# A change to a kernel

A Trainium2 kernel in raw Bass. Each change is traced through the code before it is run; then its result is given, and at the end why.

## The inputs

The reference program's inputs, by name, type and shape:

~~~text
x: float32 [8, 512, 512]
ctx_1024: float32 [8, 77, 512]
L0_xattn_Wq: float32 [512, 512]
L0_xattn_bq: float32 [512]
L0_xattn_Wk: float32 [512, 512]
L0_xattn_bk: float32 [512]
L0_xattn_Wv: float32 [512, 512]
L0_xattn_bv: float32 [512]
L0_xattn_Wo: float32 [512, 512]
L0_xattn_bo: float32 [512]
L0_ffn_ln1_weight: float32 [512]
L0_ffn_ln1_bias: float32 [512]
L0_ffn_ln2_weight: float32 [512]
L0_ffn_ln2_bias: float32 [512]
L0_ffn_qkv_weight: float32 [768, 512]
L0_ffn_proj_weight: float32 [512, 512]
L0_ffn_router_weight: float32 [512, 8]
L0_ffn_moe_w1: float32 [8, 512, 1024]
L0_ffn_moe_w2: float32 [8, 1024, 512]
~~~

## The kernel

This version passes the check below. Parts that the changes do not touch are left out, as marked.

~~~python
from contextlib import ExitStack
import concourse.bass as bass
from concourse import mybir
F32 = mybir.dt.float32
F32R = mybir.dt.float32r
I32 = mybir.dt.int32
F16 = mybir.dt.float16
ALU = mybir.AluOpType
ACT = mybir.ActivationFunctionType
X = mybir.AxisListType.X
P = 128
S = 8
L = 512
D = 512
KT = D // P
H = 16
DH = D // H
SK = 77
NKV = 4
# ... lines 20 to 22 left out
NT = S * NC
N = S * L
E = 8
# ... lines 26 to 29 left out
NBLK = E * BPE
GB = 2
GPE = BPE // GB
# ... lines 33 to 36 left out
TB = 32
FX = 7
# ... lines 39 to 66 left out
def need(engine, sem, value):
    if not isinstance(value, int) or value > 0:
        engine.wait_ge(sem, value)
def need_apart(engine, *waits):
    waits = [(sem, v if isinstance(v, int) else engine.to_reg(v)) for sem, v in waits]
    if not all(isinstance(v, int) for _, v in waits):
# ... lines 73 to 77 left out
def build(nc, a, out):
    x2d = a["x"].rearrange("b l d -> (b l) d")
# ... lines 80 to 83 left out
    with whole:
# ... lines 85 to 109 left out
        with main:
            build_main(nc, a, x2d, mid, out2d, z2d, small, logits, tops, choice, rows, weights, groups, keeper(main), sem)
# ... lines 112 to 114 left out
LP = 4
FF = LP + 10
STEPS = NT + FF + 6
EARLY_LOW = FF + 1
KEY_BANKS = (6, 7, 0, 1, 2, 3, 4, 5)
# ... lines 120 to 128 stand in the diff
    return i - lag if 0 <= i - lag < NT else None
# ... lines 130 to 142 stand in the diff
    return [job for job in jobs if job[1] is not None]
def own_bank(kind, t, j):
    if kind == "q":
# ... lines 146 to 152 stand in the diff
def psum_plan():
    place, ousted, user, turn = {}, {}, [None] * 8, [0, 3]
    def take(job, banks):
        place[job] = banks[0]
# ... lines 157 to 159 left out
    for n in range(8):
        take(("key", n, 0), [KEY_BANKS[n]])
# ... lines 162 to 165 left out
        for kind, t, j, half in psum_jobs(i):
# ... lines 167 to 174 left out
def build_main(nc, a, x2d, mid, out2d, z2d, small, logits, tops, choice, row_table, weights, groups, sb, sem):
    ident, ln1w, ln1b, ln2w, ln2b, bq, bk, mask, blocks, tmask = (
        small[n] for n in ("ident", "ln1w", "ln1b", "ln2w", "ln2b", "bq", "bk", "mask", "blocks", "tmask"))
    wr = small["wr"].rearrange("p (k e) -> p k e", e=E)
    wq = [sb("wq_hi", [P, KT, D], F32R), sb("wq_lo", [P, KT, D], F32R)]
    wo = [sb("wo_hi", [P, KT, D], F32R), sb("wo_lo", [P, KT, D], F32R)]
    kT = sb("kT", [P, KT, S * SK])
    va = sb("va", [SK, S, H, DH])
    bo = sb("bo", [P, D])
    xa = sb("xa", [P, 3, D])
    xc = sb("xc", [P, 2, D])
    xT = [sb("xT_hi", [P, KT, 2 * P], F32R), sb("xT_lo", [P, KT, 2 * P], F32R)]
    qT = sb("qT", [P, KT, 2 * P])
    pr = sb("pr", [P, 2, 4, 4, SK])
    pT = sb("pT", [SK, 4, 4, P])
# ... lines 190 to 195 stand in the diff
    expo = sb("expo", [P, 2])
    fx = sb("fx", [P, FX, D])
# ... lines 198 to 200 left out
    shared_space = sb("ctx_then_block", [P, KT * S * SK + KT * D])
# ... lines 202 to 211 left out
    cT = part(0, [KT, S * SK])
    rv = part(KT * S * SK, [KT, D])
# ... lines 214 to 216 left out
    hq, kbd = part(3072, [NKV, P]), part(3584, [NKV, 4, TB])
    vn = part(4096, [2, P])
    vbd = sb("vbd", [P, NKV, 4, DH])
    stage = fx[:, FX - 1, :]
    bv = vbd[:, :, :, :].rearrange("p g j d -> p (g j d)")
    rk = h1[:, :, 0:D]
    rpj = h1[:, :, 0:D]
    rq = fx[:, 0:4, :]
    rqkv = fx[:, 0:6, :].rearrange("p a d -> p (a d)").rearrange("p (k n) -> p k n", k=KT)
# ... lines 226 to 238 left out
    with main_psum:
        ps = main_psum.enter_context(nc.psum_tensor("main_ps", [P, 8, 512], F32))
        small_in, wv_in, wq_in, wo_in, qkv_in, pj_in, bias_in, tok_in = (
            sem(n) for n in ("small_in", "wv_in", "wq_in", "wo_in", "qkv_in", "pj_in", "bias_in", "tok_in"))
        keys_in = [sem(f"keys_in{k}") for k in range(KT)]
        xa_in = [sem(f"xa_in{n}") for n in range(3)]
        xc_in = [sem(f"xc_in{n}") for n in range(2)]
        fx_in = [sem(f"fx_in{n}") for n in range(FX)]
# ... lines 247 to 253 stand in the diff
                 "o2_mm ao_done a_hi a_lo pj_mm h0_done h1_done stat_h rstd_h z2_done base_done z2t_mm y2_done "
                 "lg_mm lg_evac cleared dve_link pool_link "
# ... lines 256 to 258 left out
        va_in = [sem(f"va_in{b}") for b in range(VB)]
        place, ousted = psum_plan()
        read_out = {
# ... lines 262 to 265 left out
            "s": lambda t, j: (s["shifted"], 2 * t + 2),
            "pv": lambda t, j: (s["o_lo"], t + 1), "z2t": lambda t, j: (s["y2_done"], 4 * t + 4),
            "pj": lambda t, j: (s["h1_done"], t + 1), "p2t": lambda t, j: (s["p2t_evac"], t + 1),
            "qkv": lambda t, j: (s["k_turned" if j else "q_turned"], t + 1),
            "lg": lambda t, j: (s["lg_evac"], t + 1), "wo": lambda t, j: (s["x2_done"], t + 1),
        }
        def bank(kind, t, j=0):
# ... lines 273 to 279 stand in the diff
            first = (f // 8) * P + (f % 8) * 16 + 4 * j
            return dram.rearrange("(s l) d -> s l d", l=L)[:, first:first + 4, :]
# ... lines 282 to 285 left out
        def split_matmuls(pe, dst, lhs, rhs):
            for k in range(KT):
                for n, (l, r) in enumerate(PASSES):
                    last = pe.matmul(dst, lhs(l, k), rhs(r, k), start=k == 0 and n == 0,
                                     stop=k == KT - 1 and n == 2)
            return last
        def parts(ap):
            return ap.rearrange("p (k n) -> p k n", k=KT)
        def value_rows(b):
            found = []
            for seq in range(S):
                first, end = max(seq * SK, P * b), min((seq + 1) * SK, P * (b + 1))
                if first < end:
                    found.append((seq, first - P * b, first - seq * SK, end - first))
            return found
        def weight_piece(i):
            n = i - 3
# ... lines 303 to 310 stand in the diff
        def _(sp):
            def load_x(t):
                need(sp, s["xt_mm"], t - 2)
                sp.dma_start(xa[:, t % 3, :], x2d[row0(t):row0(t) + P, :]).then_inc(xa_in[t % 3], 16)
            for k in range(KT):
                sp.dma_start(cT[:, k, :], a["ctx_columns"][:, k, :]).then_inc(keys_in[k], 16)
                sp.dma_start(rk[:, k, :], a["wk_rows"][:, k, :]).then_inc(keys_in[k], 16)
# ... lines 318 to 323 left out
            sp.dma_start(rv, a["wv_rows"]).then_inc(wv_in, 16)
            sp.dma_start(ro, a["wo_rows"]).then_inc(wo_in, 16)
            sp.wait_ge(s["wq_lo"], 1)
            sp.dma_start(rqkv, a["qkv_rows"]).then_inc(qkv_in, 16)
            sp.wait_ge(s["key_mm"], 8)
            sp.dma_start(rpj, a["proj_rows"]).then_inc(pj_in, 16)
# ... lines 330 to 345 stand in the diff
                    for j in range(4):
                        sp.dma_start(block_rows(z2d, f, j), h1[TB * j:TB * (j + 1), f % 4, :])\
# ... lines 348 to 355 left out
                if t is not None:
                    sp.wait_ge(s["x2_done"], t + 1)
                    sp.dma_start(mid[row0(t):row0(t) + P, :], x2[:, t % 2, :]).then_inc(x2_out[t % 2], 16)
# ... lines 359 to 381 left out
        def _(pool):
# ... lines 383 to 410 left out
            for i in range(STEPS):
# ... lines 412 to 428 left out
                if i == 2:
                    pool.wait_ge(s["wo_hi"], 1)
                    pool.tensor_tensor(wo[1][:, :, :], ro, wo[0][:, :, :].bitcast(F32), ALU.subtract)\
                        .then_inc(s["wo_lo"], 1)
                f = tile(i, FF)
                if f is not None:
                    pool.wait_ge(s["z_hi"], f + 1)
                    need(pool, s["qkv_mm"], 2 * (f - 1))
# ... lines 437 to 443 stand in the diff
                    shape = [P, NKV, 4, DH]
                    pool.tensor_tensor(vbd[:, :, :, :],
                                       bc(vn[:, f % 2, :].rearrange("p (g d) -> p g d", g=NKV), 2, shape),
                                       blocks.unsqueeze(1).unsqueeze(3).to_broadcast(shape), ALU.mult)\
                        .then_inc(s["v_spread"], 1)
                t = tile(i, LP)
                if t is not None:
                    pool.wait_ge(bias_in, 32)
                    pool.wait_ge(xc_in[t % 2], 16 * (t // 2 + 1))
                    pool.tensor_tensor(xc[:, t % 2, :], xc[:, t % 2, :], bo[:, :], ALU.add).then_inc(s["bias_x"], 1)
# ... lines 454 to 483 left out
                if piece is not None:
                    n, raw, halves, _ = piece
                    pool.wait_ge(s["piece_hi"], n + 1)
                    pool.tensor_tensor(halves[1], raw, halves[0].bitcast(F32), ALU.subtract).then_inc(s["piece_lo"], 1)
                if i == 11:
                    pool.wait_ge(s["val_mm"], VB)
                    pool.memset(kbd, 0.0).then_inc(s["cleared"], 1)
                if i == LATE:
                    pool.wait_ge(s["x2_done"], NT)
                    pool.memset(groups["xg"][:, :, :, :], 0.0).then_inc(s["xg_cleared"], 1)
                for j in FIRST_PIECES.get(i - 1, ()):
                    if j < 6:
                        weights["low"](pool, 0, 0, j)
            pool.wait_ge(s["xg_cleared"], 1)
        @block.scalar
        def _(act):
            def norm_x(t):
# ... lines 501 to 506 stand in the diff
            act.activation(wq[0][:, :, :], rq, ACT.Copy).then_inc(s["wq_hi"], 1)
            def exponentials(i):
                t = tile(i, 2)
                if t is not None:
                    for half in range(2):
# ... lines 512 to 517 stand in the diff
                    act.wait_ge(s["pv_mm"], t + 1)
                    need(act, s["wo_mm"], t)
                    act.activation(oT[0][:, :, :], parts(bank("pv", t)), ACT.Copy).then_inc(s["o_hi"], 1)
            act.dma_start(x2[0:TB, 0, 0:P], a["token_sel"]).then_inc(tok_in, 16)
            act.dma_start(x2[0:TB, 1, :], a["token_mask"]).then_inc(tok_in, 16)
# ... lines 523 to 534 stand in the diff
                    act.activation(token_mask[:, :], x2[0:TB, 1, :], ACT.Copy).then_inc(s["tok_done"], 1)
                    act.wait_ge(wo_in, 16)
                    act.activation(wo[0][:, :, :], ro, ACT.Copy).then_inc(s["wo_hi"], 1)
                t = tile(i, LP)
                if t is not None:
                    for j in range(4):
                        act.wait_ge(s["pt_mm"], 4 * t + j + 1)
                        need(act, s["pv_mm"], t)
# ... lines 543 to 548 stand in the diff
                if f is not None:
                    act.wait_ge(s["p2t_mm"], f + 1)
                    need(act, s["o2_mm"], f)
                    act.activation(p2T, parts(bank("p2t", f)), ACT.Copy).then_inc(s["p2t_evac"], 1)
                if i % 2 == 0 and tile(i, 2) is not None:
                    t = tile(i, 2)
                    act.wait_ge(small_in, 16)
                    for m in range(KT):
                        if m % 2 == 0:
                            act.wait_ge(s["q_mm"], t + m // 2 + 1)
# ... lines 559 to 562 left out
                if f is not None:
# ... lines 564 to 566 left out
                    for k in range(KT):
                        act.activation(y[:, k, :], bank("zt", f)[:, k * P:(k + 1) * P], ACT.Identity,
                                       bias=ln1b[:, k:k + 1], scale=ln1w[:, k:k + 1]).then_inc(s["y_done"], 1)
                    act.wait_ge(s["y_done"], 4 * f + 4)
                    need(act, s["qkv_mm"], 2 * (f - 1))
                    act.activation(zT[f % 2][0][:, :, :], y, ACT.Copy).then_inc(s["z_hi"], 1)
# ... lines 573 to 576 left out
                if f is not None:
# ... lines 578 to 580 left out
                    need(act, s["piece_lo"], 8)
                    act.activation(h1[:, f % 4, 0:D], fx[:, f % FX, :], ACT.Identity, bias=shift[:, f % 8:f % 8 + 1],
                                   scale=rf[:, f % 8, 1:2]).then_inc(s["h0_done"], 1)
                f = tile(i, FF + 2)
                if f is not None:
                    act.wait_ge(s["s2_sub"], f + 1)
                    act.activation(p2, p2, ACT.Exp, scale=SCALE).then_inc(s["exp2"], 1)
                f = tile(i, FF + 3)
                if f is not None:
                    act.wait_ge(s["ao_done"], f + 1)
                    need(act, s["pj_mm"], f)
                    act.activation(aT[0][:, :, :], parts(ao), ACT.Copy).then_inc(s["a_hi"], 1)
# ... lines 593 to 597 left out
                if f is not None:
                    act.wait_ge(s["lg_mm"], f + 1)
                    act.activation(logits[:, f, :], bank("lg", f)[:, 0:E], ACT.Copy).then_inc(s["lg_evac"], 1)
                f = tile(i, FF + 1)
# ... lines 602 to 608 stand in the diff
                f = tile(i, FF + 4)
                if f is not None:
                    act.wait_ge(s["z2t_mm"], f + 1)
                    need(act, s["lg_mm"], f)
                    for k in range(KT):
                        act.activation(y2[:, k, :], bank("z2t", f)[:, k * P:(k + 1) * P], ACT.Identity,
                                       bias=ln2b[:, k:k + 1], scale=ln2w[:, k:k + 1]).then_inc(s["y2_done"], 1)
# ... lines 616 to 636 left out
        def _(dve):
# ... lines 638 to 643 left out
            def stats_x(t):
                dve.wait_ge(xa_in[t % 3], 16 * (t // 3 + 1))
                need(dve, s["stat_x"], t)
                need(dve, s["rstd_x"], t - 1)
                stats(xa[:, t % 3, :], bnx, mvx[:, t % 2, :]).then_inc(s["stat_x"], 1)
# ... lines 649 to 651 left out
            def choose(a, b, third):
                shape = [P, b - a, E]
                ranked = bc(ranks, 1, shape)
                some = equal[:, 0:b - a, :]
                left = rest[:, a:b, :]
                def at_top(k, src):
                    return dve.tensor_tensor(some, src, tops[:, a:b, k:k + 1].to_broadcast(shape), ALU.is_equal)
                def lowest(k):
                    chained(dve.tensor_tensor(some, some, ranked, ALU.mult))
                    chained(dve.tensor_reduce(first[:, k, a:b], some, X, ALU.max))
                def mark(k):
                    return dve.tensor_tensor(hot[:, k, a:b, :], bc(first[:, k, a:b], 2, shape), ranked, ALU.is_equal)
                if third in (0, None):
                    dve.wait_ge(s["consts_done"], 1)
                    chained(at_top(0, logits[:, a:b, :]))
                    lowest(0)
                if third in (1, None):
                    chained(mark(0))
                    chained(dve.scalar_tensor_tensor(left, hot[:, 0, a:b, :], HUGE, logits[:, a:b, :], ALU.mult, ALU.add))
                    chained(at_top(1, left))
                if third in (2, None):
                    lowest(1)
                    chained(mark(1))
                    dve.tensor_tensor(choice["both"][:, a:b, :], hot[:, 0, a:b, :], hot[:, 1, a:b, :], ALU.add)\
                       .then_inc(s["counted"], 1)
# ... lines 677 to 685 left out
                dve.tensor_tensor(choice["both"][:, t, :], hot[:, 0, t, :], hot[:, 1, t, :], ALU.add)\
# ... lines 687 to 719 left out
            def write_rows():
                table = ps[:, place["table", 0, 0], 0:NBLK]
                empty, negative, token = (choice[c] for c in ("empty", "negative", "token"))
                dve.wait_ge(s["tabled"], 2 * NT // BATCH)
                dve.tensor_scalar(negative, table, 0.0, N / 2.0 - 1, ALU.is_lt, ALU.add)
                chained(dve.tensor_scalar(empty, table, 0.0, 2.0 * N - (N / 2.0 - 1), ALU.is_equal, ALU.mult))
# ... lines 726 to 733 stand in the diff
            def take_keys(first, end):
                for n in range(first, end):
                    m, h = divmod(n, 2)
                    dve.wait_ge(s["key_mm"], n + 1)
                    dve.tensor_scalar(kT[:, m, h * HC:(h + 1) * HC], bank("key", n)[:, 0:HC], bk[:, m:m + 1], None,
                                      ALU.add).then_inc(s["key_done"], 1)
            def low_attended(i):
                t = tile(i, LP + 1)
                if t is not None:
                    dve.wait_ge(s["o_hi"], t + 1)
                    dve.tensor_tensor(oT[1][:, :, :], parts(bank("pv", t)), oT[0][:, :, :].bitcast(F32),
                                      ALU.subtract).then_inc(s["o_lo"], 1)
# ... lines 746 to 750 left out
                    dve.tensor_tensor(xT[1][:, :, half], parts(bank("xt", t)), xT[0][:, :, half].bitcast(F32),
                                      ALU.subtract).then_inc(s["xt_lo"], 1)
            take_keys(0, 6)
            def norm_z(i):
                f = tile(i, FF - 1)
                if f is not None:
                    dve.wait_ge(s["rstd_f"], f + 1)
                    dve.wait_ge(s["val_mm"], VB)
                    need(dve, s["zt_mm"], f)
                    dve.tensor_scalar(z, fx[:, f % FX, :], mvf[:, f % 2, 0:1], rf[:, f % 8, 0:1],
                                      ALU.subtract, ALU.mult).then_inc(s["z_done"], 1)
# ... lines 762 to 767 left out
            for i in range(STEPS):
                if i == 2:
                    take_keys(6, 8)
                if i == 0 or i > EARLY_LOW + 1:
# ... lines 772 to 782 stand in the diff
                    dve.wait_ge(s["pj_mm"], f + 1)
                    dve.tensor_tensor(h1[:, f % 4, 0:D], bank("pj", f), h1[:, f % 4, 0:D], ALU.add)\
# ... lines 785 to 788 left out
                if t is not None and i > EARLY_LOW:
                    stats_x(t)
                t = tile(i, LP + 1)
                if t is not None:
                    dve.wait_ge(s["wo_mm"], t + 1)
                    dve.wait_ge(s["bias_x"], t + 1)
                    dve.wait_ge(s["tok_done"], 1)
                    need(dve, x2_out[t % 2], 16 * (t // 2))
                    dve.tensor_tensor(x2[:, t % 2, :], bank("wo", t), xc[:, t % 2, :], ALU.add)\
                       .then_inc(s["x2_done"], 1)
# ... lines 799 to 801 left out
                if f is not None:
                    dve.wait_ge(s["s2_mm"], f + 1)
                    scores = bank("s2", f).rearrange("p (b k) -> p b k", b=16)
                    need(dve, s["p2t_mm"], f)
                    if i <= LATE:
# ... lines 807 to 809 left out
                f = tile(i, FF + 3)
                if f is not None:
# ... lines 812 to 819 stand in the diff
                        dve.wait_ge(va_in[b - 1], 16 * len(value_rows(b - 1)))
                    n = min(P, S * SK - P * b)
                    dve.tensor_tensor(stage[0:n, :], bank("val", b)[0:n, :], bv[0:n, :], ALU.add)\
                       .then_inc(s["val_done"], 1)
                t = tile(i, 2)
                if t is not None:
                    dve.wait_ge(s["s_mm"], t + 1)
                    dve.wait_ge(s["wo_lo"], 1)
# ... lines 828 to 834 left out
                if f is not None:
                    dve.wait_ge(s["a_hi"], f + 1)
                    dve.tensor_tensor(aT[1][:, :, :], parts(ao), aT[0][:, :, :].bitcast(F32),
                                      ALU.subtract).then_inc(s["a_lo"], 1)
                if t is not None:
                    need(dve, s["pt_mm"], 4 * (t - 1))
                    for half in range(2):
                        if i <= FF and half == (0 if t < S else 1):
                            sooner(i + 1)
                        dve.tensor_tensor(pr[:, t % 2, 2 * half:2 * half + 2, :, :],
                                          scores[:, 2 * half:2 * half + 2, :, :],
                                          bc(nm[:, 8 * half:8 * half + 8].rearrange("p (b g) -> p b g", b=2), 3,
                                             [P, 2, 4, SK]), ALU.add).then_inc(s["shifted"], 1)
                f = tile(i, FF + 4)
                if f is not None:
                    dve.wait_ge(s["rstd_h"], f + 1)
# ... lines 851 to 856 stand in the diff
                    need(dve, s["shared2"], f - 1)
                    chained(dve.tensor_reduce(den2[:, :], p2, X, ALU.add))
# ... lines 859 to 869 stand in the diff
                                               bank("qkv", f, 1)[rows, 0:P].rearrange("p (g d) -> p g d", g=NKV))
                    k_turn.then_inc(s["k_turned"], 1)
# ... lines 872 to 875 left out
                if f is not None:
                    dve.wait_ge(s["lg_evac"], f + 1)
                    chained(dve.max(tops[:, f, :], logits[:, f, :]))
                    need(dve, s["gap_exp"], f - 1)
# ... lines 880 to 885 stand in the diff
                    later(i + 1)
                t = tile(i, -1)
                if t is not None and 0 < i <= EARLY_LOW:
                    stats_x(t)
# ... lines 890 to 907 left out
        def _(pe):
            def transposes(kind, t, src):
                bank_free(pe, kind, t)
                for k in range(KT):
                    last = pe.transpose(bank(kind, t)[:, k * P:(k + 1) * P], src[:, k * P:(k + 1) * P], ident)
                return last
# ... lines 914 to 919 stand in the diff
                if a == 0:
                    bank_free(pe, "place", 0)
                pe.wait_ge(s["counted"], batches)
                for f in range(a, b):
# ... lines 924 to 926 left out
                        pe.matmul(places[:, f + 1:NT, :], same_seq, bc(both, 1, [P, NT - 1 - f, E]), start=False,
                                  stop=False)
# ... lines 929 to 945 stand in the diff
                if tp is not None:
                    for b in range(4):
                        pe.wait_ge(s["shared"], 2 * tp + b // 2 + 1)
                        bank_free(pe, "pt", tp, b)
                        for g in range(4):
                            last = pe.transpose(bank("pt", tp, b)[0:SK, g * P:(g + 1) * P], pr[:, tp % 2, b, g, :],
                                                ident)
                        last.then_inc(s["pt_mm"], 1)
# ... lines 954 to 959 stand in the diff
                    for j in range(2):
                        bank_free(pe, "q", tq, j)
                        for m in range(2):
                            cols = slice((2 * j + m) * P, (2 * j + m + 1) * P)
                            last = split_matmuls(pe, bank("q", tq, j)[:, m * 256:(m + 1) * 256],
                                                 lambda h, k: wq[h][:, k, cols], lambda h, k: xT[h][:, k, :])
                        last.then_inc(s["q_mm"], 1)
# ... lines 967 to 975 left out
                if fs is not None:
# ... lines 977 to 982 left out
                    for g in range(NKV):
                        last = pe.matmul(bank("s2", fs)[:, g * P:(g + 1) * P], hq[:, g, :],
                                         kbd[:, g, :, :].rearrange("p j k -> p (j k)"),
                                         start=i <= LATE, stop=i <= LATE or g == NKV - 1)
                    last.then_inc(s["s2_mm"], 1)
                if fo is not None:
                    pe.wait_ge(s["p2t_evac"], fo + 1)
                    pe.wait_ge(s["v_spread"], fo + 1)
                    bank_free(pe, "o2", fo)
                    for g in range(NKV):
                        last = pe.matmul(bank("o2", fo)[:, g * P:(g + 1) * P], p2T[:, g, :],
                                         vbd[:, g, :, :].rearrange("p j d -> p (j d)"), start=True, stop=True)
# ... lines 995 to 1009 stand in the diff
                    bank_free(pe, "s", tq)
                    for g in range(4):
                        for b in range(4):
                            rows = slice(b * DH, (b + 1) * DH)
                            last = pe.matmul(ps[:, b, g * SK:(g + 1) * SK],
                                             qT[rows, g, (tq % 2) * P:(tq % 2 + 1) * P],
                                             kT[rows, g, (tq % S) * SK:(tq % S + 1) * SK], start=True, stop=True)
                    last.then_inc(s["s_mm"], 1)
                if fq is not None:
                    pe.wait_ge(s["piece_lo"], 8)
# ... lines 1020 to 1023 left out
                for k in range(KT):
                    if fq is not None:
                        for n, (l, r) in enumerate(PASSES):
                            last = pe.matmul(bank("qkv", fq, 0), zT[fq % 2][l][:, k, :], wqkv[r][:, k, 0:D],
# ... lines 1028 to 1030 left out
                    if fr is not None:
                        pe.wait_ge(s["y2_done"], 4 * fr + k + 1)
                        last = pe.matmul(bank("lg", fr)[:, 0:E], y2[:, k, :], wr[:, k, :], start=k == 0,
# ... lines 1034 to 1043 left out
                if tp is not None:
# ... lines 1045 to 1049 left out
                    for g in range(4):
                        for b in range(4):
                            last = pe.matmul(bank("pv", tp)[b * DH:(b + 1) * DH, g * P:(g + 1) * P],
# ... lines 1053 to 1062 left out
            for b in range(2 * NT // BATCH):
                pe.wait_ge(s["hots"], b + 1)
                for n in range(BATCH):
                    last = pe.matmul(ps[:, place["table", 0, 0], 0:NBLK], choice["hot_row"][:, b % 2, :, n],
# ... lines 1067 to 1083 left out
CH = 8
PER = 2 * GPE
TURN = (2, 3, 1, 4, 0)
def table_col(g, b):
    e, turn = divmod(g.s, GPE)
    at = At(g.c, g.off - turn + TURN[turn], PER)
    return at.count(GB, b)
def expert_weights(a, sb, sem):
# ... lines 1092 to 1100 left out
    def weights_free(engine, c, p, j):
        if isinstance(c, int) and c == 0:
            return
        last = At(c, GPE * p - GPE - 1, PER)
# ... lines 1105 to 1125 left out
    def low(pool, c, p, j):
        n = At(c, CH * p + j, 2 * CH)
        pool.wait_ge(s["w_hi"], n.count(1, 1))
        weights_free(pool, c, p, j)
        pool.tensor_tensor(weight_piece(p, 1, j), raw[:, j % 2, :],
                           weight_piece(p, 0, j).bitcast(F32), ALU.subtract).then_inc(s["w_lo"], 1)
    return {"w1": w1, "w2": w2, "load": load, "high": high, "low": low, "counts": s}
def build_experts(nc, out2d, z2d, small, rows_table, weights, groups, sb, sem):
    ident, ln2w, ln2b = small["ident"], small["ln2w"], small["ln2b"]
    w1, w2, load, high, low = (weights[n] for n in ("w1", "w2", "load", "high", "low"))
# ... lines 1136 to 1139 left out
    xT = [[sb(f"gT_{p}{h}", [P, KT, GB * P], F32R) for h in range(2)] for p in range(2)]
# ... lines 1141 to 1143 left out
    W = GB * P
    with ExitStack() as st:
        pT = st.enter_context(nc.psum_tensor("gather_ps", [P, GB, 512], F32))
        pH = st.enter_context(nc.psum_tensor("hidden_ps", [P, 4, 512], F32))
        pY = st.enter_context(nc.psum_tensor("expert_ps", [P, GB, 512], F32))
# ... lines 1149 to 1167 left out
        def _(sp):
# ... lines 1169 to 1174 left out
        def weights_free(engine, c, p, j):
            if isinstance(c, int) and c == 0:
                return
            last = At(c, GPE * p - GPE - 1, PER)
# ... lines 1179 to 1182 left out
        def split_pieces(c, i):
# ... lines 1184 to 1186 left out
            at = (0, 2, 4, 6, 7, 8)
            return [(c, p, j) for j in range(at[g], at[g + 1])]
        @block.gpsimd
        def _(pool):
# ... lines 1191 to 1195 left out
            def step(c, i):
# ... lines 1197 to 1211 left out
                if g.within(NG):
                    need(pool, scattered[GB - 1], g.count(16))
                    for k in range(GB):
                        need_apart(pool, (s["summed"], g.count(GB, k + 1)))
# ... lines 1216 to 1221 stand in the diff
            for k in range(GB):
                pool.wait_ge(scattered[k], 16 * NG)
        @block.scalar
        def _(act):
# ... lines 1226 to 1245 left out
        def _(dve):
# ... lines 1247 to 1283 left out
        def _(pe):
            def turn_rows(c, i):
                g = At(c, i - 4, PER)
                if g.within(NG):
                    need(pe, s["yk_done"], g.count(KT))
                    for k in range(GB):
                        pe.wait_ge(gathered[g.s % 2][k], g.turns(2, 16, 16))
                        for m in range(KT):
                            last = pe.transpose(pT[:, k, m * P:(m + 1) * P], xg[:, g.s % 2, k, m * P:(m + 1) * P],
# ... lines 1293 to 1296 left out
            def step(c, i):
                g = At(c, i - 6, PER)
                if g.within(NG):
# ... lines 1300 to 1304 left out
                    with pe.If(row < N):
                        for q in range(4):
                            need(pe, s["gelu"], g.count(4, q - 3))
                            for f in range(2):
                                cols = slice((2 * q + f) * P, (2 * q + f + 1) * P)
                                for k in range(KT):
                                    if q == 0 and f == 0:
                                        pe.wait_ge(s["xt_lo"], g.count(KT, k + 1))
                                    for n, (l, r) in enumerate(PASSES):
                                        last = pe.matmul(pH[:, q, f * W:(f + 1) * W], w1[p][l][:, k, cols],
# ... lines 1315 to 1328 left out
                if g.within(NG):
# ... lines 1330 to 1335 left out
                    with pe.If(row < N):
                        for k in range(GB):
                            need(pe, s["summed"], g.count(GB, k - 1))
                            for f in range(FT):
                                for n, (l, r) in enumerate(PASSES):
                                    last = pe.matmul(pY[:, k, :], hT[par][l][:, f, k * P:(k + 1) * P],
# ... lines 1342 to 1352 left out
def constants(np):
# ... lines 1354 to 1357 left out
    place = block * 4 + pos
# ... lines 1359 to 1403 left out
~~~

## The check

Each version is built for the chip and then run in the instruction-level simulator with its race detector on. The run must end, and the outputs must be finite and agree with the reference within bounds. A version can fail by a data race, a semaphore race, a deadlock, NaN or inf, wrong values, a read of memory that it has not written, or a refusal by the build. The simulator fills memory that was never written with NaN and refuses most reads of bytes that still belong to an earlier tile.

## Change 1, to the kernel above

~~~diff
--- before.py
+++ after.py
@@ -120,9 +120,11 @@
 LATE = NT + LP + 2
 FIRST_PIECES = {LATE: (0,), LATE + 2: (1,), LATE + 4: (2,), LATE + 6: (3,), LATE + 7: (4,), LATE + 8: (5,),
                 LATE + 9: (6,), LATE + 10: (7,)}
-LATE_LOW = {LATE + 11: 6, LATE + 12: 7}
+LATE_LOW = {LATE + 11: 6}
 VB = -(-S * SK // P)
-CHOICES = {STEPS - 7: (0, 26, 0), STEPS - 6: (0, 26, 1), STEPS - 5: (0, 26, 2), STEPS - 2: (26, 31, None)}
+VALUES = {2: ((0, 0), (1, 2)), 3: ((2, 2),), 4: ((3, -1), (4, 2))}
+VALUE_BANKS = (4, 5, 4, 6, 5)
+CHOICES = {STEPS - 7: (0, 26, 0), STEPS - 6: (0, 26, 1), STEPS - 5: (0, 26, 2), STEPS - 3: (26, 31, None)}
 COUNTS = {STEPS - 4: (0, 9, 1), STEPS - 3: (9, 18, 1), STEPS - 2: (18, 26, 1), STEPS - 1: (26, 31, 2)}
 PASSES = ((0, 0), (0, 1), (1, 0))
 def tile(i, lag):
@@ -130,13 +132,15 @@
 def psum_jobs(i):
     tx, tq, tp, tw = tile(i, 1), tile(i, 2), tile(i, LP), tile(i, LP + 1)
     fz, fq, fs, fo, ft, fr = (tile(i, FF + n) for n in range(6))
-    jobs = [("xt", tx, 0, 1)] + [("pt", tp, j, 0) for j in range(4)] + [("p2t", fo, 0, 0)]
+    def values(stage):
+        return [("val", b, 0, 1) for b, at in VALUES.get(i, ()) if at == stage]
+    jobs = values(-1) + [("xt", tx, 0, 1)] + [("pt", tp, j, 0) for j in range(4)] + [("p2t", fo, 0, 0)]
+    jobs += values(0)
     if i % 2 == 0:
         jobs += [("q", tq, 0, 0), ("q", tq, 1, 0)]
     jobs += [("wo", tw, 0, 1), ("zt", fz, 0, 0)] if i == FF + 1 else [("zt", fz, 0, 0), ("wo", tw, 0, 1)]
     jobs += [("s2", fs, 0, 1), ("o2", fo, 0, 1)]
-    if 0 <= i - 2 < VB:
-        jobs += [("val", i - 2, 0, 1)]
+    jobs += values(2)
     jobs += [("s", tq, 0, 0), ("qkv", fq, 0, 1),
              ("lg", fr, 0, 1), ("qkv", fq, 1, 1)]
     jobs += [("z2t", ft, 0, 1), ("pv", tp, 0, 1), ("pj", fo, 0, 1)]
@@ -146,7 +150,9 @@
         return j
     if kind == "zt":
         return 2
-    if kind in ("pt", "val"):
+    if kind == "val":
+        return VALUE_BANKS[t]
+    if kind == "pt":
         return 4 + j % 2
     odd = {"xt": t, "pv": t + LP - 1, "wo": t + LP + 1}[kind] % 2
     return 6 + odd
@@ -190,6 +196,7 @@
     oT = [sb("oT_hi", [P, KT, P], F32R), sb("oT_lo", [P, KT, P], F32R)]
     x2 = sb("x2", [P, 2, D])
     wqkv = [sb("wqkv_hi", [P, KT, QKV], F32R), sb("wqkv_lo", [P, KT, QKV], F32R)]
+    cTh = [w[:, :, 0:S * SK] for w in wqkv]
     wpj = [sb("wpj_hi", [P, KT, D], F32R), sb("wpj_lo", [P, KT, D], F32R)]
     token_sel = sb("token_sel", [TB, P], F32R)
     token_mask = sb("token_mask", [TB, 16 * TB], F32R)
@@ -247,7 +254,7 @@
         x2_out = [sem(f"x2_out{n}") for n in range(2)]
         z2_out = [sem(f"z2_out{n}") for n in range(4)]
         base_out = [sem(f"base_out{n}") for n in range(FX)]
-        names = ("tok_done key_mm key_done val_mm val_done wq_hi wq_lo wo_hi wo_lo piece_hi piece_lo "
+        names = ("tok_done key_hi key_lo key_mm key_done val_mm val_done wq_hi wq_lo wo_hi wo_lo piece_hi piece_lo "
                  "stat_x rstd_x normed_x xt_mm xt_hi xt_lo q_mm q_evac s_mm shifted exp_done rec_done shared pt_mm "
                  "pt_evac pv_mm o_hi o_lo wo_mm bias_x x2_done stat_f rstd_f shift_f z_done zt_mm y_done z_hi z_lo "
                  "qkv_mm q_turned k_turned v_kept v_spread s2_mm s2_sub exp2 rec2_done shared2 p2t_mm p2t_evac "
@@ -273,7 +280,10 @@
             return ps[:, place[kind, t, j], :]
         def bank_free(pe, kind, t, j=0):
             for old, t_old, j_old in ousted[kind, t, j]:
-                pe.wait_ge(*read_out[old](t_old, j_old))
+                if old == "s" and place[kind, t, j] < 2:
+                    pe.wait_ge(s["shifted"], 2 * t_old + 1)
+                else:
+                    pe.wait_ge(*read_out[old](t_old, j_old))
         def row0(t):
             return (t % S) * L + (t // S) * P
         def block_rows(dram, f, j):
@@ -303,8 +313,8 @@
             if not 0 <= n < 8:
                 return None
             if n < 4:
-                return n, rqkv[:, n, :], [w[:, n, :] for w in wqkv], qkv_in
-            return n, rpj[:, n - 4, :], [w[:, n - 4, :] for w in wpj], pj_in
+                return n, rpj[:, n, :], [w[:, n, :] for w in wpj], pj_in
+            return n, rqkv[:, n - 4, :], [w[:, n - 4, :] for w in wqkv], qkv_in
         HC = S * SK // 2
         block = main_psum.enter_context(nc.Block())
         @block.sync
@@ -330,16 +340,15 @@
             for i in range(STEPS):
                 if 0 < i < NT - 2:
                     load_x(i + 2)
-                b = i - 3
-                if 0 <= b < VB:
+                t = tile(i, LP)
+                if t is not None:
+                    need(sp, s["x2_done"], t - 1)
+                    sp.dma_start(xc[:, t % 2, :], x2d[row0(t):row0(t) + P, :]).then_inc(xc_in[t % 2], 16)
+                for b, _ in VALUES.get(i - 1, ()):
                     sp.wait_ge(s["val_done"], b + 1)
                     for seq, row, key, n in value_rows(b):
                         sp.dma_start(va[key:key + n, seq, :, :].rearrange("p h d -> p (h d)"), stage[row:row + n, :])\
                           .then_inc(va_in[b], 16)
-                t = tile(i, LP)
-                if t is not None:
-                    need(sp, s["x2_done"], t - 1)
-                    sp.dma_start(xc[:, t % 2, :], x2d[row0(t):row0(t) + P, :]).then_inc(xc_in[t % 2], 16)
                 f = tile(i, FF + 6)
                 if f is not None:
                     sp.wait_ge(s["weighed"], f + 1)
@@ -437,7 +446,7 @@
                     pool.tensor_tensor(zT[f % 2][1][:, :, :], y, zT[f % 2][0][:, :, :].bitcast(F32), ALU.subtract)\
                         .then_inc(s["z_lo"], 1)
                 f = tile(i, FF + 2)
-                if f is not None:
+                if f is not None and f + FF + 1 <= LATE:
                     pool.wait_ge(s["v_kept"], f + 1)
                     pool.wait_ge(s["val_done"], VB)
                     need(pool, s["o2_mm"], f)
@@ -501,6 +510,10 @@
                 act.wait_ge(s["rstd_x"], t + 1)
                 act.activation(xa[:, t % 3, :], xa[:, t % 3, :], ACT.Identity, bias=shift_x[:, t % 2:t % 2 + 1],
                                scale=rx[:, t % 2:t % 2 + 1]).then_inc(s["normed_x"], 1)
+            for k in range(KT):
+                act.wait_ge(keys_in[k], 32)
+                act.activation(cTh[0][:, k, :], cT[:, k, :], ACT.Copy)
+                act.activation(wpj[0][:, k, :], rk[:, k, :], ACT.Copy).then_inc(s["key_hi"], 1)
             for t in range(2):
                 norm_x(t)
             act.wait_ge(wq_in, 16)
@@ -512,6 +525,13 @@
                         act.wait_ge(s["shifted"], 2 * t + half + 1)
                         shares = pr[:, t % 2, 2 * half:2 * half + 2, :, :]
                         act.activation(shares, shares, ACT.Exp, scale=SCALE).then_inc(s["exp_done"], 1)
+            def normed_high(i):
+                t = tile(i, 1)
+                if t is not None:
+                    act.wait_ge(s["xt_mm"], t + 1)
+                    need(act, s["q_mm"], 2 * (t // 2))
+                    act.activation(xT[0][:, :, (t % 2) * P:(t % 2 + 1) * P], parts(bank("xt", t)), ACT.Copy)\
+                        .then_inc(s["xt_hi"], 1)
             def high_halves(i):
                 t = tile(i, LP)
                 if t is not None:
@@ -523,12 +543,9 @@
             act.dma_start(bv, a["L0_xattn_bv"].partition_broadcast(P)).then_inc(bias_in, 16)
             act.dma_start(bo[:, :], a["L0_xattn_bo"].partition_broadcast(P)).then_inc(bias_in, 16)
             for i in range(STEPS):
-                t = tile(i, 1)
-                if t is not None:
-                    act.wait_ge(s["xt_mm"], t + 1)
-                    need(act, s["q_mm"], 2 * (t // 2))
-                    act.activation(xT[0][:, :, (t % 2) * P:(t % 2 + 1) * P], parts(bank("xt", t)), ACT.Copy)\
-                        .then_inc(s["xt_hi"], 1)
+                turned_first = i % 2 == 1 and LP <= i <= FF
+                if not turned_first:
+                    normed_high(i)
                 if i == 2:
                     act.wait_ge(tok_in, 32)
                     act.activation(token_sel[:, :], x2[0:TB, 0, 0:P], ACT.Copy)
@@ -543,6 +560,8 @@
                         act.activation(pT[:, j, :, :],
                                        bank("pt", t, j)[0:SK, :].rearrange("p (g n) -> p g n", g=4),
                                        ACT.Copy).then_inc(s["pt_evac"], 1)
+                if turned_first:
+                    normed_high(i)
                 if 0 < i <= FF:
                     exponentials(i - 1)
                 f = tile(i, FF + 3)
@@ -602,7 +621,15 @@
                 if f is not None:
                     act.wait_ge(s["qkv_mm"], 2 * f + 2)
                     need(act, s["v_spread"], f - 1)
-                    act.activation(vn[:, f % 2, :], bank("qkv", f, 1)[:, P:2 * P], ACT.Copy).then_inc(s["v_kept"], 1)
+                    if i <= LATE:
+                        act.activation(vn[:, f % 2, :], bank("qkv", f, 1)[:, P:2 * P], ACT.Copy).then_inc(s["v_kept"], 1)
+                    else:
+                        act.wait_ge(s["v_spread"], f)
+                        need(act, s["o2_mm"], f)
+                        for b in range(4):
+                            last = act.activation(vbd[:, :, b, :], bank("qkv", f, 1)[:, P:2 * P]
+                                                  .rearrange("p (g d) -> p g d", g=NKV), ACT.Copy, scale=blocks[:, b:b + 1])
+                        last.then_inc(s["v_spread"], 1)
                 t = tile(i, 0)
                 if t is not None and i >= FF + 2:
                     norm_x(t)
@@ -726,8 +753,13 @@
                 chained(dve.tensor_tensor(token, table, empty, ALU.add))
                 chained(dve.tensor_tensor(token, token, negative, ALU.add))
                 chained(dve.tensor_copy(row_table[:, :], token))
-            for t in range(2):
-                stats_x(t)
+            for k in range(KT):
+                dve.wait_ge(s["key_hi"], k + 1)
+                dve.tensor_tensor(cTh[1][:, k, :], cT[:, k, :], cTh[0][:, k, :].bitcast(F32), ALU.subtract)
+                dve.tensor_tensor(wpj[1][:, k, :], rk[:, k, :], wpj[0][:, k, :].bitcast(F32), ALU.subtract)\
+                   .then_inc(s["key_lo"], 1)
+                if k % 2 == 1:
+                    stats_x(k // 2)
             dve.wait_ge(s["wq_hi"], 1)
             dve.tensor_tensor(wq[1][:, :, :], rq, wq[0][:, :, :].bitcast(F32), ALU.subtract).then_inc(s["wq_lo"], 1)
             dve.wait_ge(small_in, 16)
@@ -772,11 +804,11 @@
                     low_attended(i)
                     low_normed(i)
                 sooner, later = (low_attended, low_normed) if i % 2 == 0 else (low_normed, low_attended)
+                if i in CHOICES and i < STEPS - 3:
+                    choose(*CHOICES[i])
                 if i in LATE_LOW:
                     dve.wait_ge(weights["counts"]["w_lo"], LATE_LOW[i])
                     weights["low"](dve, 0, 0, LATE_LOW[i])
-                if i in CHOICES:
-                    choose(*CHOICES[i])
                 f = tile(i, FF + 4)
                 if f is not None:
                     dve.wait_ge(s["h0_done"], f + 1)
@@ -812,8 +844,7 @@
                     dve.wait_ge(s["o2_mm"], f + 1)
                     need(dve, s["a_lo"], f)
                     dve.transpose(ao, bank("o2", f)).then_inc(s["ao_done"], 1)
-                b = i - 2
-                if 0 <= b < VB:
+                for b, _ in VALUES.get(i, ()):
                     dve.wait_ge(s["val_mm"], b + 1)
                     dve.wait_ge(bias_in, 32)
                     if b > 0:
@@ -851,6 +882,12 @@
                     dve.wait_ge(s["base_done"], f + 1)
                     dve.tensor_scalar(h1[:, f % 4, 0:D], h1[:, f % 4, 0:D], mvh[:, f % 2, 0:1], rh[:, f % 2:f % 2 + 1],
                                       ALU.subtract, ALU.mult).then_inc(s["z2_done"], 1)
+                f = tile(i, FF + 1)
+                if f is not None:
+                    dve.wait_ge(s["qkv_mm"], 2 * f + 1)
+                    dve.wait_ge(s["cleared"], 1)
+                    need(dve, s["s2_mm"], f)
+                    dve.transpose(hq, parts(bank("qkv", f, 0))).then_inc(s["q_turned"], 1)
                 f = tile(i, FF + 2)
                 if f is not None:
                     dve.wait_ge(s["exp2"], f + 1)
@@ -859,11 +896,11 @@
                     dve.reciprocal(rec2[:, f % 2, :], den2[:, :]).then_inc(s["rec2_done"], 1)
                 f = tile(i, FF + 1)
                 if f is not None:
-                    dve.wait_ge(s["qkv_mm"], 2 * f + 1)
-                    dve.wait_ge(s["cleared"], 1)
-                    need(dve, s["s2_mm"], f)
-                    dve.transpose(hq, parts(bank("qkv", f, 0))).then_inc(s["q_turned"], 1)
-                    dve.wait_ge(s["v_kept"], f + 1)
+                    if i <= LATE:
+                        dve.wait_ge(s["v_kept"], f + 1)
+                    else:
+                        dve.wait_ge(s["v_spread"], f + 1)
+                        dve.wait_ge(s["qkv_mm"], 2 * f + 2)
                     for j in range(4):
                         rows = slice(TB * j, TB * (j + 1))
                         k_turn = dve.transpose(kbd[rows, :, j, :],
@@ -880,6 +917,8 @@
                     dve.tensor_tensor(gap[:, f % 2:f % 2 + 1], tops[:, f, 1:2], tops[:, f, 0:1], ALU.subtract).then_inc(s["gap"], 1)
                 if i <= LATE:
                     stats_f(i)
+                if i in CHOICES and i >= STEPS - 3:
+                    choose(*CHOICES[i])
                 if i <= FF:
                     if t is None:
                         sooner(i + 1)
@@ -914,6 +953,16 @@
             def turn_z(f):
                 pe.wait_ge(s["z_done"], f + 1)
                 transposes("zt", f, z).then_inc(s["zt_mm"], 1)
+            def values(i, stage):
+                for b, at in VALUES.get(i, ()):
+                    if at == stage:
+                        pe.wait_ge(wv_in, 16)
+                        bank_free(pe, "val", b)
+                        n = min(P, S * SK - P * b)
+                        for k in range(KT):
+                            last = pe.matmul(bank("val", b)[0:n, :], cT[:, k, P * b:P * b + n], rv[:, k, :],
+                                             start=k == 0, stop=k == KT - 1)
+                        last.then_inc(s["val_mm"], 1)
             def count_places(a, b, batches):
                 ahead, same_seq, lower_seq = (choice["orders"][:, m * P:(m + 1) * P] for m in range(3))
                 places = ps[:, place["place", 0, 0], 0:NT * E].rearrange("p (t e) -> p t e", e=E)
@@ -929,17 +978,22 @@
                     last = pe.matmul(places[:, f, :], ahead, both, start=False, stop=f == NT - 1)
                 return last
             for k in range(KT):
-                pe.wait_ge(keys_in[k], 32)
-                for n in range(8):
-                    m, h = divmod(n, 2)
-                    last = pe.matmul(bank("key", n)[:, 0:HC], rk[:, k, m * P:(m + 1) * P], cT[:, k, h * HC:(h + 1) * HC],
-                                     start=k == 0, stop=k == KT - 1)
-                    if k == KT - 1:
-                        last.then_inc(s["key_mm"], 1)
+                pe.wait_ge(s["key_hi"], k + 1)
+                for n_pass, (w, c) in enumerate(PASSES):
+                    if n_pass == 1:
+                        pe.wait_ge(s["key_lo"], k + 1)
+                    for n in range(8):
+                        m, h = divmod(n, 2)
+                        final = k == KT - 1 and n_pass == 2
+                        last = pe.matmul(bank("key", n)[:, 0:HC], wpj[w][:, k, m * P:(m + 1) * P],
+                                         cTh[c][:, k, h * HC:(h + 1) * HC], start=k == 0 and n_pass == 0, stop=final)
+                        if final:
+                            last.then_inc(s["key_mm"], 1)
             pe.wait_ge(small_in, 16)
             for i in range(STEPS):
                 tx, tq, tp, tw = tile(i, 1), tile(i, 2), tile(i, LP), tile(i, LP + 1)
                 fz, fq, fs, fo, ft, fr = (tile(i, FF + n) for n in range(6))
+                values(i, -1)
                 if tx is not None:
                     pe.wait_ge(s["normed_x"], tx + 1)
                     transposes("xt", tx, xa[:, tx % 3, :]).then_inc(s["xt_mm"], 1)
@@ -954,6 +1008,7 @@
                 if fo is not None:
                     pe.wait_ge(s["shared2"], fo + 1)
                     transposes("p2t", fo, p2.rearrange("p b k -> p (b k)")).then_inc(s["p2t_mm"], 1)
+                values(i, 0)
                 if i % 2 == 0 and tq is not None:
                     pe.wait_ge(s["xt_lo"], tq + 2)
                     pe.wait_ge(s["wq_lo"], 1)
@@ -995,15 +1050,7 @@
                     last.then_inc(s["o2_mm"], 1)
                 if i in COUNTS:
                     count_places(*COUNTS[i])
-                b = i - 2
-                if 0 <= b < VB:
-                    pe.wait_ge(wv_in, 16)
-                    bank_free(pe, "val", b)
-                    n = min(P, S * SK - P * b)
-                    for k in range(KT):
-                        last = pe.matmul(bank("val", b)[0:n, :], cT[:, k, P * b:P * b + n], rv[:, k, :],
-                                         start=k == 0, stop=k == KT - 1)
-                    last.then_inc(s["val_mm"], 1)
+                values(i, 2)
                 if tq is not None:
                     pe.wait_ge(s["q_evac"], 4 * (tq // 2) + 4)
                     pe.wait_ge(s["key_done"], 8)
@@ -1216,6 +1263,8 @@
                         pool.indirect_dma_start(out=out2d[:, :], out_offset=rows(g, k), in_=og[:, k, :],
                                                 in_offset=None, bounds_check=N - 1, oob_is_err=False,
                                                 compute_op=ALU.add).then_inc(scattered[k], 16)
+                if isinstance(c, int) and c == 0 and i == 5:
+                    low(pool, 0, 0, CH - 1)
                 for piece in split_pieces(c, i):
                     low(pool, *piece)
             pipeline(pool, step)
~~~

### Trace

1. The diff in order.
 - Tables: `LATE_LOW` loses piece 7. `VALUES` and `VALUE_BANKS` (4,5,4,6,5) place five value blocks in steps 2 to 4. The last `CHOICES` entry moves to STEPS-3.
 - `psum_jobs` and `own_bank`: the "val" jobs get stages -1, 0 and 2.
 - `cTh`: views of `wqkv`, 616 columns. New semaphores `key_hi` and `key_lo`.
 - `bank_free`: a shorter wait for an old "s" when `place[kind, t, j] < 2`.
 - `weight_piece`: pieces 0-3 now fill `wpj`, pieces 4-7 fill `wqkv`.
 - SP: the `xc` load moves up, and value copies follow `VALUES.get(i - 1)`.
 - Pool: the `vbd` spread only for `f + FF + 1 <= LATE`.
 - ACT: key high halves, `normed_high` moved on some odd steps, late `vbd` written from PSUM.
 - DVE: key low halves, value loop, earlier `hq` turn, other k_turn waits, moved `choose`.
 - PE: three-pass keys and `values(i, stage)`.
 - Experts: Pool makes low piece 7 at i == 5.

2. Keys. ACT copies `cT` and `rk` after `keys_in[k]` reaches 32, then raises `key_hi`. The increment sits on the second copy; ScalarE is a strict FIFO, so it follows the first. DVE waits `key_hi` k+1, writes both low halves, and raises `key_lo`. PE pass 0 reads w=0,c=0 after `key_hi`; passes 1 and 2 read the low halves after `key_lo`. Start is at k=0, pass 0 only, and each of the eight groups has its own bank. Every half is written before it is read.

3. Is the scratch in `wpj`/`wqkv` overwritten too early? Piece 0 into `wpj` needs `pj_in`, and SP issues `rpj` only after `sp.wait_ge(s["key_mm"], 8)`. ACT reaches pieces 4-7 after pieces 0-3, so `wqkv` is covered as well. `rqkv` in `fx[:, 0:6]` now stays live until piece 7 at i=10. The first `fx` load of z rows needs tile 7, whose `x2_done` (DVE, i=12) waits `bias_x` 8 from Pool at i=11, behind the piece. The load line itself is left out. `stage` is slot 6, outside `rqkv`.

4. Does the value chain deadlock at i=2? DVE b=1 waits `va_in[0]`, which SP issues in its step 3 after `load_x(5)`, needing `xt_mm` 3, made by PE in step 3. PE step 2 needs key_done 7 (bank 4, key 6) and 8 (bank 5, key 7); both come from `take_keys(6, 8)`, ahead of the value loop. `s(0)` needs only q_evac 4 and those keys. `xt(2)` uses bank 6, whose last user `xt(0)` was lowered in DVE step 0, and stats for tile 2 end DVE step 1. PE thus reaches `xt(2)` without DVE's b=1.

5. Same at i=4. Block 3 in bank 6 ousts `xt(2)`, lowered by `later(3)` or `sooner(3)` in DVE step 2. Block 4 in bank 5 ousts pt j=3, freed by ACT. DVE b=4 waits `va_in[3]`, from SP step 5 after xt_mm 5. PE's `xt(4)` in bank 6 waits val_done 4, which precedes b=4. The pv(0) waits on `va_in` are left out; in the earlier order blocks 3 and 4 came after step 4, so pv(0) could not have waited for them there. No cycle appears.

6. Now `bank_free`. A scores job spans four banks: PE writes `ps[:, b, g * SK:(g + 1) * SK]` for b=0..3. DVE reads them by halves, `scores[:, 2 * half:2 * half + 2, :, :]`: half 0 is banks 0-1 (shifted 2t+1), half 1 is banks 2-3 (shifted 2t+2). For a one-bank job such as q in bank 0 or 1, the shorter wait is exact. For zt in bank 2 the old wait stays.

7. What happens when the new job is itself "s"? `take` does `place[job] = banks[0]`. The take call for "s" is left out, but the banks it uses are 0..3, so the recorded first bank is 0 unless the list is ordered oddly. The test `place["s", t, 0] < 2` is then true. At odd i there is no q job, and before FF no zt job, so `s(t)` replaces `s(t-1)` in all four banks, including 2 and 3.

8. By numbers at i=3, tq=1. The old user is `s(0)`. The wait becomes `shifted >= 1` instead of 2. PE then issues g=0, b=0,1,2,3; the third and fourth matmuls write banks 2 and 3. At that time DVE step 2 has finished only half 0; its next instruction reads banks 2 and 3 for `pr[:, 0, 2:4]`, 616 elements per partition.

9. Does another wait close it? PE step 3 before `s(1)`: normed_x 3 and xt bank 6 (xt(0)); val 2 in bank 4 waits val_done 1; q_evac 4; key_done 8. None follows `shifted` 2. At i=5: xt(4) waits val_done 4, pt(1) waits shares of tile 1, and wo(0) in bank 7 ousts pv(0), needing o_lo 1. `low_attended(5)` is `sooner` in DVE step 4 and runs before half 0 while t < S. `s(3)` then waits shifted 5, and half 1 of `s(2)` is the value 6. Still open. For t=0 the timing is tight too: DVE was held by the `va_in[0]` DMA, so PE is likely already parked at `shifted >= 1`.

10. The Trainium skill's page "PSUM — Partial Sum Buffer" says a TensorE write and a VectorE read in one bank and quadrant at once is a collision, with no arbitration. Banks 2 and 3 at i=3 meet exactly that. At even i, q takes banks 0-1 but `s` still ousts `s(t-1)` in 2-3 with the short wait; there q also needs xt_lo tq+2, the `sooner` low_normed, which is again before half 0 for t<S, so it adds no order past half 1.

11. Late `vbd`: ACT reads the PSUM qkv bank and writes SBUF with a [P,1] scale, which is legal. It waits v_spread f and o2_mm f, and only the last of four copies increments. k_turn waits v_spread f+1 and so follows the ACT read of the same bank. Early `hq` still waits qkv_mm 2f+1, cleared and s2_mm. `choose` at STEPS-3 follows `tops`, and COUNTS at STEPS-1 waits counted 2. Piece 7 low is on Pool, and `low` waits w_hi 8.

12. Weighing: keys, weight pieces, value order and late spread close on printed lines. The shortened scores wait lets `s(t)` overwrite banks 2-3 while half 1 of `s(t-1)` is still unread, first at i=3, with nothing else ordering the pair. An unprinted link is that "s" is placed at bank 0. The forecast is a data race on PSUM.

Verdict before the run: it fails with a data race (chance of passing: 10 in 100).

### Result

The version failed with a data race.

~~~text
PsumBankConflict: PSUM bank conflict (core 0): PE WRITE(main_ps) and the earlier DVE READ(main_ps) both use PSUM bank 2, partitions 0-31, and nothing orders them: the earlier instruction is DVE instruction #31 and engine PE is only synchronized with DVE instructions through #30.
Prior Instruction I-4612 : DVE TensorTensor out=[dt.float32@pr_set+616:[[2464, 128], [1, 616]]] in=[dt.float32@main_ps_set+1024:[[4096, 128], [512, 2], [1, 308]], dt.float32@nm_set+8:[[16, 128], [1, 8], [0, 77]]] op=AluOpType.add  update:S[shifted]++1
Current Instruction I-7534 :  PE Matmult out=[dt.float32@main_ps_set+1024:[[4096, 128], [1, 77]]] in=[dt.float32@kT_set+157773:[[2464, 32], [1, 77]], dt.float32@qT_set+65664:[[1024, 32], [1, 128]]] start_tensor_calc=True stop_tensor_calc=True tile_size=(32, 128) tile_position=(64, 0) 
~~~

## Trying a fix

Steps 7 and 8 found this: DVE's #31, I-4612, is half 1, reading from offset 1024 (bank 2); PE's scores matmul I-7534 writes there, synchronized only through #30. Only a single-bank successor may take the short wait, so `bank_free` must exclude new `s` jobs.

~~~diff
--- before.py
+++ after.py
@@ -281,5 +281,5 @@
         def bank_free(pe, kind, t, j=0):
             for old, t_old, j_old in ousted[kind, t, j]:
-                if old == "s" and place[kind, t, j] < 2:
+                if old == "s" and kind != "s" and place[kind, t, j] < 2:
                     pe.wait_ge(s["shifted"], 2 * t_old + 1)
                 else:
~~~

Each new scores job now waits for `shifted` 2t+2 of its predecessor, as before the change, while one-bank jobs in banks 0 and 1 keep the short wait. DVE reaches half 1 without needing the new scores: at steps 3 and 5 the transposes that SP needs come earlier on PE. The remaining risk is a second fault in the moved value blocks, the late `vbd` copies or expert piece 7, partly behind left-out lines. Chance of passing: 77 in 100.

The patched version deadlocked.

~~~text
DeadlockException: Deadlock detected!
simulate(): machine quiescent with 20 timeline(s) still parked — deadlock:
  core 0 I-12976: parked on SemWait { wait: SyncWait { sync_type: semaphore, id: 180, ant_name: Some("z_done"), wait_mode: sem_ge_imm, wait_value: Some(27), wait_reg: None }, receive_overhead_ns: 12 }
  core 0 I-2092: parked on SemWait { wait: SyncWait { sync_type: semaphore, id: 218, ant_name: Some("gap_exp"), wait_mode: sem_ge_imm, wait_value: Some(21), wait_reg: None }, receive_overhead_ns: 35 }
  core 0 I-2094: parked on DeviceAcquire { device: Engine { engine: Pool, component: WAIT_STAGE }, role: OTHER, parts: DeviceParts { mask: 65535, mode: 0 } }
  core 0 I-2096: parked on DeviceAcquire { device: Engine { engine: Pool, component: WAIT_STAGE }, role: OTHER, parts: DeviceParts { mask: 65535, mode: 0 } }
[cut]
~~~

### A second try, on top of the first

The first fault is gone; this deadlock was behind it. The cut message names `z_done` 27 and `gap_exp` 21. `norm_z` makes z 26 at DVE step 39, the first after `LATE` 38, so DVE likely stopped there. At step 39, f=24: `k_turn` waits `v_spread` 25; ACT's late copy waits `o2_mm` 24, which is block 23's, issued by PE in step 40 behind s2(24), which reads `kbd`, the result of that `k_turn`. The likely s2 wait on `k_turned` closes the ring. `vbd` has one buffer, so filling it cannot move up to lag FF+1, and here it stays at lag FF+2. Reading PSUM there would outlive the bank, released by `k_turned`. Hence ACT keeps `vn` at FF+1, DVE waits `v_kept`, and ACT still does the late spread, from `vn`, one step later.

~~~diff
--- before.py
+++ after.py
@@ -622,13 +622,14 @@
                     act.wait_ge(s["qkv_mm"], 2 * f + 2)
                     need(act, s["v_spread"], f - 1)
-                    if i <= LATE:
-                        act.activation(vn[:, f % 2, :], bank("qkv", f, 1)[:, P:2 * P], ACT.Copy).then_inc(s["v_kept"], 1)
-                    else:
-                        act.wait_ge(s["v_spread"], f)
-                        need(act, s["o2_mm"], f)
-                        for b in range(4):
-                            last = act.activation(vbd[:, :, b, :], bank("qkv", f, 1)[:, P:2 * P]
-                                                  .rearrange("p (g d) -> p g d", g=NKV), ACT.Copy, scale=blocks[:, b:b + 1])
-                        last.then_inc(s["v_spread"], 1)
+                    act.activation(vn[:, f % 2, :], bank("qkv", f, 1)[:, P:2 * P], ACT.Copy).then_inc(s["v_kept"], 1)
+                f = tile(i, FF + 2)
+                if f is not None and i > LATE + 1:
+                    act.wait_ge(s["v_kept"], f + 1)
+                    act.wait_ge(s["v_spread"], f)
+                    need(act, s["o2_mm"], f)
+                    for b in range(4):
+                        last = act.activation(vbd[:, :, b, :], vn[:, f % 2, :].rearrange("p (g d) -> p g d", g=NKV),
+                                              ACT.Copy, scale=blocks[:, b:b + 1])
+                    last.then_inc(s["v_spread"], 1)
                 t = tile(i, 0)
                 if t is not None and i >= FF + 2:
@@ -897,9 +898,5 @@
                 f = tile(i, FF + 1)
                 if f is not None:
-                    if i <= LATE:
-                        dve.wait_ge(s["v_kept"], f + 1)
-                    else:
-                        dve.wait_ge(s["v_spread"], f + 1)
-                        dve.wait_ge(s["qkv_mm"], 2 * f + 2)
+                    dve.wait_ge(s["v_kept"], f + 1)
                     for j in range(4):
                         rows = slice(TB * j, TB * (j + 1))
~~~

DVE's key turn no longer depends on `vbd`. At ACT step 40 the copy of f=25 waits `qkv_mm` 52, which PE raises after o2(23), so the spread of f=24 adds no later wait. Pool covers f up to 23 and ACT f 24 to 31; both `vn` slots stay guarded by `v_spread`. The bank is read before `v_kept`. What remains is risk in the moved `choose`, the counts and expert piece 7, which the run had not yet reached. Chance of passing: 77 in 100.

The patched version passed the check.

The run confirms both patches together: no race and no deadlock in the simulator (not run on a chip). They cure the faults. Given up: late blocks written straight from PSUM; they pass through `vn` again, though ACT still spreads them. "The likely s2 wait on `k_turned` closes the ring" guesses at left-out lines and is not needed: PE's o2(23) waits `p2t_evac` 24, which ACT makes in step 40, behind its own late copy. The printed part of the deadlock message does not name that copy; the ring is read from the printed lines, and the passing run bears it out.

## Why change 1 failed

The rule comes from the PSUM page: a TensorE write and a VectorE read of one bank and quadrant must be ordered. Before the change every successor of a scores job waited 2t+2, which protected all four banks.

The second fault has its own rule: an in-order queue must not wait for a result that needs a later instruction of the same queue. ACT's late copy at FF+1+f waited for o2 of tile f-1. PE issues that o2 after `p2t_evac` f, an ACT instruction of step FF+2+f. Before the change Pool filled `vbd` at lag FF+2, so ACT's queue held no such wait. The patched version puts ACT's spread at that lag, behind the step's p2T copy.

On a chip the page gives a collision error and wrong data if the write and the read of the first fault overlap; such a run is not run here.

The trace in hindsight. The forecast of a data race was right. Steps 7 and 8 decided it. Step 12 is false where it says that the late spread closes "on printed lines", and step 11 misses the same: it lists ACT's wait on `o2_mm` f without asking where that count is made. The first patched run showed the deadlock once the race was gone. The patched version lacks both. The placement of "s" in step 7 rested on a left-out call; the message bears it out. Step 5 inferred the pv waits from the earlier order, and step 9's parked PE was a timing guess. Step 10 looks only at `xt_lo` and misses an order at even `i` from 4 up to `FF`: scores wait for `q_evac`, and ACT reaches that step's q copies (their lines are left out) only after `exponentials(i - 1)` has waited for both halves of the previous tile. The hazard at i=3 is not covered by this.

To carry over. When a bank-free wait is shortened by the new job's first bank, test it for new jobs that span several banks. When work moves to another in-order queue, check that its wait is not met only by a later instruction of that queue.
